# A change to a kernel

A Trainium2 kernel in raw Bass. Each change is traced through the code before it is run; then its result is given, and at the end why.

## The inputs

From the reference program:

~~~python
kernel_name = 'mk_gps_d1_gnn_r8_0d03de'
~~~

The reference program's inputs, by name, type and shape:

~~~text
x: float32 [6250, 256]
src: int32 [100000]
dst: int32 [100000]
L0_gnn_W1: float32 [256, 256]
L0_gnn_b1: float32 [256]
L0_gnn_W2: float32 [256, 256]
L0_gnn_b2: float32 [256]
L0_mix_kln_weight: float32 [8, 1, 32]
L0_mix_kln_bias: float32 [8, 1, 32]
L0_mix_vln_weight: float32 [8, 1, 32]
L0_mix_vln_bias: float32 [8, 1, 32]
L0_ffn_gate_w: float32 [256, 8]
L0_ffn_gate_b: float32 [8]
L0_ffn_w1: float32 [8, 256, 1024]
L0_ffn_b1: float32 [8, 1024]
L0_ffn_w2: float32 [8, 1024, 256]
L0_ffn_b2: float32 [8, 256]
~~~

## The kernel

This version passes the check below. Parts that the changes do not touch are left out, as marked.

~~~python
from contextlib import ExitStack
import concourse.bass as bass
from concourse import mybir
ALU = mybir.AluOpType
ACT = mybir.ActivationFunctionType
AX = mybir.AxisListType
F32 = mybir.dt.float32
F16 = mybir.dt.float16
BF16 = mybir.dt.bfloat16
I32 = mybir.dt.int32
U32 = mybir.dt.uint32
U16 = mybir.dt.uint16
ds = bass.ds
P = 128
N, D = 6250, 256
NB = -(-N // P)
LASTROWS = N - (NB - 1) * P
LD = 4
HD = 3
E = 100000
EP = 125
EC = E // EP
# ... lines 23 to 31 left out
GR = 16
RING = 2 * GR
GW = 544
SR, SB = 16, 8
AR = 4
KR = 8
LB = 4
CW = 2
CU = 16
AGW = D + 1
XO, RW = AGW, AGW + D + 1
NOROW = 1 << 20
LN_EPS, HEAD_EPS = 1e-5, 1e-5
def chunk_plan():
    plan, c0, t0 = [], 0, 0
    for cols in (352, 448):
        tiles = (cols * EP + NB * (P - 1)) // P
        tiles = -(-tiles // SB) * SB
        plan.append((c0, cols, t0, tiles))
        c0 += cols
        t0 += tiles
    assert c0 == EC
    return plan
CHUNKS = chunk_plan()
VSHARE = 3
TILES = sum(c[3] for c in CHUNKS)
WMAX = max(c[1] for c in CHUNKS)
TMAX = max(c[3] for c in CHUNKS)
B7 = 7
NQ = 7
assert TMAX <= 2 * WMAX and HD <= LD and NB % HD == 1 and NB % NQ == 0 and NB // NQ % 2 == 1 and CAPR >= TQ * (P + TM2) >= CAP and EP * EC == E and TMAX <= 512 and NB % B7 == 0
T0 = CHUNKS[0][3]
COLS0, COLS1 = CHUNKS[0][1], CHUNKS[1][1]
HEAD0, KV_AT = 1, 1 + NB // HD + 1
OWN0 = KV_AT
assert len(CHUNKS) == 2 and OWN0 * GR + 4 * NB < CHUNKS[1][3] and NB % LD == 1 and COLS1 % LB == 0
# ... lines 68 to 76 stand in the diff
    split = rank + NB + RB1
    sort = split + 5
    decode = sort + COLS1
    costs = [430] * NB + [8000] + [1100] * (NB + RB1) + [700] * 5 + ([1070] + [350] * (LB - 1)) * (COLS1 // LB) + [3000]
    assert len(costs) == decode + 1
    done, k, spent, total = [], 0, 0, sum(costs)
    for t in range(T0):
        while k < len(costs) and spent < total * (t + 1) // (T0 - RING):
# ... lines 85 to 87 left out
    assert done[-1] == len(costs)
    assert all(b - a < RB1 for a, b in zip(done, done[1:]) if rank <= a < split)
    return done, place, rank, sort, decode
SIDE, PLACE, RANK, SORT, DECODE = side_plan()
PLACE_AT = next(t for t in range(T0) if SIDE[t] > PLACE)
DECODE_AT = next(t for t in range(T0) if SIDE[t] > DECODE)
def side_by(t, first, n):
    return n if t >= T0 else min(max(SIDE[t] - first, 0), n) if t >= 0 else 0
def columns_by(t):
    return min(max(SIDE[t] - SORT, 0), COLS1) if t >= 0 else 0
def xcols(b):
    return ds(b * RW + XO, D)
def xblocks(XA, b, nb):
    return XA[:, ds(b * RW, nb * RW)].rearrange("p (j w) -> p j w", w=RW)[:, :, XO:XO + D]
def load_weights(eng, w1, w2, b2, f1, f2, fb2, e, s_w):
    eng.dma_start(w1[:, :].rearrange("p (k f) -> p k f", k=2),
                  f1[ds(e, 1), :, :].rearrange("a (k p) f -> p (a k) f", p=P)).then_inc(s_w, 16)
    eng.dma_start(w2[:, :].rearrange("p (f d) -> p f d", f=FT),
                  f2[ds(e, 1), :, :].rearrange("a (f p) d -> p (a f) d", p=P)).then_inc(s_w, 16)
    eng.dma_start(b2[:, :], fb2[ds(e, 1), :].partition_broadcast(P)).then_inc(s_w, 16)
class Tally:
    def __init__(self, sem):
        self.sem, self.base, self.i, self.k, self.j = sem, 0, 0, 0, 0
    def loop(self, i, k):
        self.base, self.i, self.k, self.j = self.base + self.j, i, k, 0
    def end(self, n):
        assert self.j == self.k, (self.sem, self.j, self.k)
# ... lines 115 to 118 left out
    def value(self, back=0):
# ... lines 120 to 126 left out
def build_program(nc, x, src, dst, w1t, w2t, gb1, gb2, kw, kb, vw, vb, gate_w, gate_b, f1, fb1, f2, fb2, out):
# ... lines 128 to 131 left out
    with ExitStack() as ctx:
        def sb(name, shape, dt):
            return ctx.enter_context(nc.sbuf_tensor(name, shape, dt))
        k = {
# ... lines 136 to 140 left out
            "parts": sb("parts", [P, 2], F32),
# ... lines 142 to 147 left out
            "w_0": sb("w_0", [P, GR * GW // 2], F32),
            "b2_0": sb("b2_0", [P, D], F32),
            "s_w0": ctx.enter_context(nc.semaphore("weights_0")),
            "psum": [ctx.enter_context(nc.psum_tensor(f"bank{i}", [P, 512], F32)) for i in range(8)],
            "zst": ctx.enter_context(nc.semaphore("expert_rows_zeroed")),
        }
        k["w1_0"], k["w2_0"] = k["w_0"][:, 0:2 * F], k["w_0"][:, 2 * F:2 * F + FT * D]
        with ExitStack() as c2:
            k["XA"] = c2.enter_context(nc.sbuf_tensor("XA", [P, NB * RW], F32))
# ... lines 157 to 162 left out
def edges(nc, ctx, kk, dram, x, src, dst, w1t, w2t, gb1, gb2, kw, kb, vw, vb, gate_w, gate_b):
    def sb(name, shape, dt):
        return ctx.enter_context(nc.sbuf_tensor(name, shape, dt))
    def sem(name):
        return ctx.enter_context(nc.semaphore(name))
    tab, buf = dram["tab"], dram["buf"]
    parts = kk["parts"]
    XA, ident, upper, upinc, ones, eps = (kk[n] for n in ("XA", "ident", "upper", "upinc", "ones", "eps"))
    W1, W2, brow, gw, gb = (kk[n] for n in ("W1", "W2", "brow", "gw", "gb"))
# ... lines 172 to 177 stand in the diff
    G2 = kk["w_0"][:, :].bitcast(F16)
    ones16 = sb("ones16", [P, 2], F16)
    zero16 = sb("zero16", [P, P], F16)
    zero32 = sb("zero32", [P, P], F32)
    iota_t = sb("iota_t", [P, TMAX], F16)
# ... lines 183 to 191 left out
    work = sb("work", [P, 8 * EC], BF16)
    srci = work[:, 0:2 * EC].bitcast(I32)
    dsti = work[:, 2 * EC:4 * EC].bitcast(I32)
    tmpi = work[:, 4 * EC:6 * EC].bitcast(I32)
    tmpj = work[:, 6 * EC:8 * EC].bitcast(I32)
    cen = work[:, 0:2 * LD * D].bitcast(F32)
    sqr = work[:, 2 * LD * D:4 * LD * D].bitcast(F32)
    KW = P + 1
    xs, xts = cen[:, 0:2 * D], cen[:, 2 * D:4 * D]
    kn = work[:, 4 * LD * D:4 * LD * D + 2 * LD * 2 * KW].bitcast(F32)
    blk = sb("blk", [P, EC], BF16)
    v1 = sb("v1", [P, EC], F32)
    v2 = sb("v2", [P, EC], F32)
    onesw = sb("onesw", [P, WMAX], BF16)
    cum = sb("cum", [P, 3 * WMAX], F32)
    pos = sb("pos", [P, WMAX], F32)
    tf = sb("tf", [P, WMAX], F32)
    iota_i = cum[:, 0:TMAX].bitcast(I32)
    posi = cum[:, 0:WMAX].bitcast(I32)
    tli = cum[:, WMAX:2 * WMAX].bitcast(I32)
# ... lines 212 to 214 left out
    before = sb("before", [P, P], BF16)
# ... lines 216 to 219 left out
    begin16 = cum[:, 2 * WMAX:2 * WMAX + WMAX // 2].bitcast(BF16)
    mcol = sb("mcol", [P, 4], F32)
    mcoli = sb("mcoli", [P, 4], I32)
# ... lines 223 to 229 stand in the diff
    DI = HT[:, :].bitcast(I32)
    idx = sb("idx", [P, TILES], I32)
# ... lines 232 to 239 stand in the diff
    lane16 = cum[:, 2 * WMAX:2 * WMAX + WMAX // 2].bitcast(F16)
    hs = sb("hs", [P, LD * HEADS], F32)
    hm = sb("hm", [P, LD * HEADS], F32)
# ... lines 243 to 247 left out
    s_v = sem("vector_steps")
    s_pad = sem("x_padding_zero")
    s_nrm = sem("ln_scale")
    s_stat, s_sd, s_xn, s_hi, s_lo = sem("ln_statistics"), sem("ln_std"), sem("xn_ready"), sem("high_part"), sem("low_part")
    s_tb = [sem("parts_stored_0"), sem("parts_stored_1")]
    s_tbc = sem("parts_read")
    s_mk, s_mu, s_bg, s_cp = sem("masks_made"), sem("masks_multiplied"), sem("begins_ready"), sem("places_copied")
# ... lines 255 to 261 stand in the diff
    s_cen, s_sq, s_ss, s_hstd, s_kn, s_kg = (sem(n) for n in (
        "heads_centred", "heads_squared", "heads_variance", "heads_std", "heads_normal", "heads_multiplied"))
    s_zero, s_agg = sem("zeros_ready"), sem("sums_zero")
# ... lines 265 to 268 left out
    s_w2s, s_w2n, s_w2m, s_w2r, s_parts = (sem(n) for n in (
        "w2_squared", "w2_norms", "w2_largest_norm", "w2_norm_root", "parts_scale"))
    s_tt, s_tc, s_tm = sem("table_x_transposed"), sem("table_x_t_copied"), sem("table_products")
    s_xr = [sem(f"x_again_{n}") for n in range(LD)]
    s_x0 = sem("x_added_again")
    s_past = sem("past_a_wait")
    block = ctx.enter_context(nc.Block())
    def masked(c, m):
        return mask[0:EP, m % B7 * WMAX:m % B7 * WMAX + CHUNKS[c][1]]
# ... lines 278 to 280 left out
    def _(sp):
# ... lines 282 to 284 left out
        sp.dma_start(XA[0:LASTROWS, xcols(NB - 1)], x[(NB - 1) * P:N, :]).then_inc(s_xl, 16)
        sp.sem_inc(s_x, 16)
        with sp.Fori(0, NB // (2 * LD)) as i:
            sp.wait_ge(s_x, i * 16 + 16)
            sp.dma_start(xblocks(XA, i * (2 * LD), 2 * LD),
                         x[ds(i * (2 * LD * P), 2 * LD * P), :].rearrange("(j p) d -> p j d", p=P)).then_inc(s_x, 16)
        sp.wait_ge(s_zero, 1)
        flat, zeros = buf.rearrange("r w -> (r w)").rearrange("(p n) -> p n", p=P), G[:, 0:GR * 2 * D].bitcast(F32)
        per, width = NX * CAPR * RW // P, GR * D
# ... lines 294 to 296 left out
        for n, row in enumerate((vw, vb)):
# ... lines 298 to 307 left out
    def _(pool):
        pool.iota(iota_i[:, :], [[1, TMAX]], base=0, channel_multiplier=0).then_inc(s_pc, 1)
# ... lines 310 to 313 left out
                           pattern=[[-1, P]], channel_multiplier=1).then_inc(s_pc, 1)
        pool.affine_select(out=upper[:, :], in_=ones[:, :], compare_op=ALU.is_gt, fill=0.0, base=0,
                           pattern=[[1, P]], channel_multiplier=-1).then_inc(s_pc, 1)
# ... lines 317 to 323 stand in the diff
            pool.dma_start(tab[rows, :].rearrange("(j p) d -> p j d", p=P),
                           TB[:, o:o + nb * 2 * D].rearrange("p (j d) -> p j d", j=nb)).then_inc(s_tb[h], 16)
        with pool.Fori(0, NB // (2 * LD)) as i:
            for h in range(2):
                store(h, LD, ds((i * 2 + h) * (LD * P), LD * P), i * 2 + (h + 1))
# ... lines 329 to 332 left out
        pool.memset(G[:, 0:GR * 2 * D].bitcast(F32), 0.0).then_inc(s_zero, 1)
        pool.memset(G2[:, 2 * D:GR * GW:GW], 1.0).then_inc(s_one, 1)
        pool.wait_ge(zst, 16 * -(-(NX * CAPR * RW // P) // (GR * D)))
        pool.memset(G[:, 2 * D:GR * GW:GW], 1.0).then_inc(s_one, 1)
        pool.wait_ge(s_one, 2)
        for t in range(TILES):
            if t in (0, T0):
# ... lines 340 to 346 left out
    def _(act):
# ... lines 348 to 350 left out
        act.dma_start(gw[:, :].rearrange("p (k o) -> p k o", k=2), gate_w.rearrange("(k p) o -> p k o", p=P)).then_inc(s_par, 16)
        act.dma_start(gb[:, :], gate_b.rearrange("(a n) -> a n", a=1).partition_broadcast(P)).then_inc(s_par, 16)
        for n, col in enumerate((kw, kb)):
# ... lines 354 to 359 stand in the diff
            act.activation(lnsd[:, h * LD:h * LD + nb], lnmv[:, 2 * h * LD + 1:2 * (h * LD + nb):2], ACT.Sqrt,
                           bias=eps[:, :]).then_inc(s_sd, 1)
        def normal(h, nb, b, k):
            act.wait_ge(s_nrm, k)
            for j in range(nb):
                q = h * LD + j
                ins = act.activation(XA[:, xcols(b + j)], XA[:, xcols(b + j)], ACT.Identity, bias=lnmr[:, q:q + 1],
                                     scale=lnrs[:, q:q + 1])
            ins.then_inc(s_xn, 1)
        def turned(g, nb):
            act.wait_ge(s_tt, g + 1)
            if g >= 2:
                act.wait_ge(s_tm, g - 1)
            act.activation(xT[g % 2][:, 0:nb * D], psV[g % 2][:, 0:nb * D], ACT.Copy).then_inc(s_tc, 1)
        def high(g, nb):
            u, d = g // 2, g % 2
            act.wait_ge(s_tm, g + 1)
            if u >= 2 and d == 0:
                act.wait_ge(s_tb[u % 2], 16 * (u // 2))
            o = (u % 2 * LD + 2 * d) * 2 * D
# ... lines 380 to 394 stand in the diff
                    act.wait_ge(s_parts, 1)
# ... lines 396 to 422 stand in the diff
            act.wait_ge(s_ss, m + 1)
            act.activation(hq[:, 0:nb * HEADS], hq[:, 0:nb * HEADS], ACT.Sqrt, scale=1.0 / (HC - 1)).then_inc(s_hstd, 1)
        with act.Fori(0, NB // HD) as m:
# ... lines 426 to 428 left out
        def own(b, h):
            act.wait_ge(s_xt, b + 1)
            act.activation(xs[:, h * D:(h + 1) * D], XA[:, xcols(b)], ACT.Copy).then_inc(s_xs, 1)
            act.wait_ge(s_xt, b + 3)
            act.wait_ge(s_xp, b + 1)
            act.activation(xts[:, h * D:(h + 1) * D], psV[h][:, 0:D], ACT.Copy).then_inc(s_xtc, 1)
# ... lines 435 to 437 left out
    def _(pe):
        pe.wait_ge(s_pc, 7)
        pe.wait_ge(s_dc, 2)
        pe.sem_inc(s_col, KR)
        pe.sem_inc(s_kg, 1)
        pe.sem_inc(s_xt, 2)
        pe.sem_inc(s_xp, 2)
        def turn(g, b, nb):
            if g % 2 == 0:
                pe.wait_ge(s_xn, g // 2 + 1)
            if g >= 2:
                pe.wait_ge(s_tc, g - 1)
            for j in range(nb):
                for k in range(2):
                    o = (b + j) * RW + XO + k * P
                    ins = pe.transpose(psV[g % 2][:, (2 * j + k) * P:(2 * j + k + 1) * P], XA[:, o:o + P], ident[:, :])
            ins.then_inc(s_tt, 1)
        def table(g, nb):
            pe.wait_ge(s_tc, g + 1)
            if g >= 4:
                pe.wait_ge(s_lo, g // 2 - 1)
            for j in range(nb):
                for k in range(2):
                    ins = pe.matmul(psM[g % 4][:, j * D:(j + 1) * D], xT[g % 2][:, (2 * j + k) * P:(2 * j + k + 1) * P],
                                    W2[:, k * D:(k + 1) * D], start=(k == 0), stop=(k == 1))
            ins.then_inc(s_tm, 1)
        def table_of(i, between):
            turn(4 * i, 8 * i, 2)
            for g in range(4 * i, 4 * i + 4):
                between(g % 4)
                if g < 4 * i + 3:
                    turn(g + 1, 2 * g + 2, 2)
                table(g, 2)
            between(4)
        def counted(c, b, pp):
            cols = CHUNKS[c][1]
# ... lines 474 to 477 left out
        def place(c, pq):
            tiles = CHUNKS[c][3]
            pe.wait_ge(s_mc, c + 1)
            pe.matmul(pq[0:SROWS, 0:1], ends[0:NB, :], mc16[0:NB, 0:1], start=True, stop=True).then_inc(s_ec, 1)
            pe.wait_ge(s_ge, c + 1)
            pe.matmul(pq[0:1, 0:tiles], ones16[0:NB, 0:1], ge[0:NB, 0:tiles], start=True, stop=True).then_inc(s_bk, 1)
        def ranked(c, b, ring):
            cols = CHUNKS[c][1]
# ... lines 486 to 490 left out
            if b >= len(ring):
                pe.wait_ge(s_cp, c * NB + b - len(ring) + 1)
            out = ring[b % len(ring)][0:EP, 0:cols]
            pe.matmul(out, before[0:EP, 0:EP], masked(c, m), start=True, stop=False)
            pe.matmul(out, of_row[0:SROWS, b:b + 1].to_broadcast([SROWS, EP]), begin16[0:SROWS, 0:cols],
# ... lines 496 to 503 stand in the diff
                                HT[0:EP, q * TMAX:q * TMAX + tiles], start=False, stop=False, skip_group_check=True)
# ... lines 505 to 511 stand in the diff
            if t == 0:
                pe.wait_ge(s_one, 2)
# ... lines 514 to 520 left out
            pe.matmul(psA[t % AR][:, 0:AGW], lhs, g[:, o + D:o + 2 * D + 1], start=True, stop=True)
            pe.matmul(psA[t % AR][:, 0:D], lhs, g[:, o:o + D], start=False, stop=True, skip_group_check=True).then_inc(s_tile, 1)
        pe.wait_ge(s_par, 16 * 9)
        pe.wait_ge(s_w2s, 1)
        for k in range(2):
# ... lines 526 to 555 stand in the diff
            if t == 0:
                pe.wait_ge(s_dec, 1)
            if t <= PLACE_AT:
                for k in range(side_by(t - 2, 0, NB), side_by(t - 1 if t < PLACE_AT else T0, 0, NB)):
                    counted(1, k, psV[0])
            if t == PLACE_AT:
                place(1, psV[1])
            for k in range(side_by(t - 2, RANK, NB), side_by(t - 1, RANK, NB)):
                ranked(1, k, (psV[0], psV[1], psG[0], psG[1]))
            if columns_by(t - 2) == 0 < columns_by(t - 1):
                pe.wait_ge(s_cp, 2 * NB)
                clear(1)
# ... lines 568 to 574 stand in the diff
        def products(m, pieces, last):
            for piece in pieces:
                j, h = piece // 2, piece % 2
                o = (j * 2 + h) * KW
                ins = pe.matmul(psG[h][:, 0:KW], kn[:, o:o + P], kn[:, o:o + KW], start=False, stop=False,
                                skip_group_check=True)
                if piece == last:
                    ins.then_inc(s_kg, 1)
        def own(b, part):
            h = b % 2
            if part == 0:
                pe.wait_ge(s_xs, b + 1)
                pe.wait_ge(s_xtc, b + 1)
                for n in range(2):
                    ins = pe.transpose(psV[h][:, n * P:(n + 1) * P], xs[:, h * D + n * P:h * D + (n + 1) * P], ident[:, :])
# ... lines 590 to 597 left out
        for h in range(2):
            pe.matmul(psG[h][:, 0:KW], zero32[:, :], W1[:, 0:KW], start=True, stop=False, skip_group_check=True)
        for t in range(T0, TILES):
            g, s = (t - T0) // GR, (t - T0) % GR
            if g == KV_AT and s == 0:
                for h in range(2):
                    ins = pe.matmul(psG[h][:, 0:KW], zero32[:, :], W1[:, 0:KW], start=False, stop=True,
                                    skip_group_check=True)
                ins.then_inc(s_kg, 1)
                for h in range(2):
                    pe.wait_ge(s_dg, h + 1)
                    pe.matmul(psV[0][:, h * P:(h + 1) * P], ones[:, :], kvw[:, (4 + h) * P:(5 + h) * P], start=True,
# ... lines 610 to 620 left out
    def _(v):
        step_count = Tally(s_v)
        step = step_count.add
        def wait(back=0):
            v.wait_ge(s_v, step_count.value(back))
# ... lines 626 to 632 stand in the diff
        v.wait_ge(s_pc, 7)
        v.tensor_copy(iota_t[:, :], iota_i[:, :])
        v.tensor_scalar(iota_1[:, :], iota_i[:, 0:P], 1.0, None, ALU.add)
# ... lines 636 to 642 left out
        wait()
        v.memset(to_row[:, NB - 1:NB], 1.0)
        v.memset(to_row[:, 64 + NB - 1:64 + NB], 1.0)
# ... lines 646 to 652 stand in the diff
        wait()
        v.tensor_copy(blk[0:EP, :], tmpi[0:EP, :])
        step(v.tensor_copy(v1[0:EP, :], tmpj[0:EP, :]))
# ... lines 656 to 659 left out
        step(v.tensor_scalar(v2[0:EP, :], tmpj[0:EP, :], 256.0, 1.0, ALU.mult, ALU.add))
        wait()
        step(v.tensor_tensor(v2[0:EP, :], v2[0:EP, :], tmpi[0:EP, :], ALU.add))
        wait()
        def stats(h, nb, at):
            for j in range(nb):
                q = h * LD + j
                step(v.bn_stats(lnst[:, 6 * q:6 * q + 6], XA[:, at(j)]))
            wait()
            v.sem_inc(s_past, 1)
# ... lines 670 to 673 left out
        def scale(h, nb, k):
# ... lines 675 to 677 left out
            v.scalar_tensor_tensor(out=lnmr[:, h * LD:h * LD + nb], in0=lnmv[:, 2 * h * LD:2 * (h * LD + nb):2],
                                   scalar=-1.0, in1=lnrs[:, h * LD:h * LD + nb], op0=ALU.mult, op1=ALU.mult).then_inc(s_nrm, 1)
        def low(h, nb, k):
            o = h * LD * 2 * D
            tb = TB[:, o:o + nb * 2 * D].rearrange("p (j d) -> p j d", j=nb)
            for d in range(-(-nb // 2)):
                w = min(2, nb - 2 * d)
                v.wait_ge(s_hi, k + d)
                ins = v.scalar_tensor_tensor(out=tb[:, 2 * d:2 * d + w, 0:D],
                                             in0=psM[2 * h + d][:, 0:w * D].rearrange("p (j d) -> p j d", j=w),
                                             scalar=parts[:, 0:1], in1=tb[:, 2 * d:2 * d + w, D:2 * D],
# ... lines 689 to 713 stand in the diff
        step(v.tensor_scalar(parts[:, 1:2], parts[:, 1:2], TINY, 1.0 / PARTS, ALU.max, ALU.mult))
        wait()
        v.reciprocal(parts[:, 0:1], parts[:, 1:2]).then_inc(s_parts, 1)
        def source_onehots(t):
            v.tensor_tensor(S[:, t % SR * P:(t % SR + SB) * P].rearrange("p (j n) -> p j n", n=P),
                            iota_1[:, :].unsqueeze(1).to_broadcast([P, SB, P]),
                            srcl[:, t:t + SB].unsqueeze(2).to_broadcast([P, SB, P]), ALU.is_equal).then_inc(s_S, 1)
        offsets = []
        def tile(t):
            if (t if t < T0 else t - T0) % GR == 0:
                many = min(GR, (T0 if t < T0 else TILES) - t)
                offsets[:] = nc.values_load_multi_w_load_instructions(
                    buck[0:1, t:t + many], engines=[mybir.EngineType.DVE], min_val=0, max_val=(NB - 1) * RW,
                    skip_runtime_bounds_check_because="the place step clamps the tiles' blocks to NB - 1")[1]
            if t in (0, T0):
                source_onehots(t)
            if t % SB == SB // 2 and t + SB // 2 not in (T0, TILES):
# ... lines 731 to 734 left out
            o = offsets[(t if t < T0 else t - T0) % GR]
            v.tensor_tensor(XA[:, ds(o, AGW)], XA[:, ds(o, AGW)], psA[t % AR][:, 0:AGW], ALU.add).then_inc(s_ev, 1)
        v.sem_inc(s_xtc, 2)
        v.sem_inc(s_xa, 2)
        v.memset(kn[:, P:LD * 2 * KW:KW], 1.0)
        def mask_of(c, m, b):
            c0, cols = CHUNKS[c][0:2]
            if m >= B7:
                v.wait_ge(s_mu, m - B7 + 1)
            v.tensor_scalar(masked(c, m), blk[0:EP, c0:c0 + cols], iota_b[0:EP, b:b + 1], None,
                            ALU.is_equal).then_inc(s_mk, 1)
        def place(c, pp, pq):
            _, cols, ch0, tiles = CHUNKS[c]
            R = SROWS
            v.wait_ge(s_mu, (2 * c + 1) * NB)
            step(v.tensor_tensor_scan(summed[0:R, 0:cols], onesw[0:R, 0:cols], pp[0:R, 0:cols], 0.0, ALU.mult, ALU.add))
            wait()
            step(v.tensor_scalar(mcoli[0:R, 0:1], summed[0:R, cols - 1:cols], float(P - 1), None, ALU.add))
            wait()
            step(v.tensor_scalar(mcoli[0:R, 1:2], mcoli[0:R, 0:1], 7, None, ALU.logical_shift_right))
            wait()
            v.tensor_copy(mc16[0:NB, 0:1], mcoli[0:NB, 1:2]).then_inc(s_mc, 1)
            step(v.tensor_copy(mcol[0:R, 0:1], mcoli[0:R, 1:2]))
            wait()
            v.wait_ge(s_ec, c + 1)
            step(v.tensor_scalar(mcol[0:R, 1:2], pq[0:R, 0:1], mcol[0:R, 0:1], float(P), ALU.subtract, ALU.mult))
            step(v.tensor_copy(mcol[0:NB, 2:3], pq[0:NB, 0:1]))
            wait()
            step(v.scalar_tensor_tensor(out=begins[0:R, 0:cols], in0=summed[0:R, 0:cols], scalar=mcol[0:R, 1:2],
                                        in1=pp[0:R, 0:cols], op0=ALU.add, op1=ALU.subtract))
            v.tensor_scalar(ge[0:NB, 0:tiles], iota_t[0:NB, 0:tiles], mcol[0:NB, 2:3], None, ALU.is_ge).then_inc(s_ge, 1)
            wait()
            step(v.tensor_copy(begin16[0:R, 0:cols], begins[0:R, 0:cols]))
            wait()
            v.tensor_tensor(begin16[64:R, 0:cols], begins[64:R, 0:cols], begin16[64:R, 0:cols],
                            ALU.subtract).then_inc(s_bg, 1)
            v.wait_ge(s_bk, c + 1)
            step(v.tensor_scalar(buck[0:1, ch0:ch0 + tiles], pq[0:1, 0:tiles], float(NB - 1), float(RW),
                                 ALU.min, ALU.mult))
            wait()
            v.sem_inc(s_pl, 1)
        def rank(c, r, ring):
            cols, n = CHUNKS[c][1], len(ring)
            m = (2 * c + 1) * NB + r
            if r < NB:
                if r >= B7:
                    v.wait_ge(s_cp, c * NB + r - B7 + 1)
                mask_of(c, m, r)
            if r >= n:
                b = r - n
                v.wait_ge(s_mu, m - n + 1)
                if b:
                    v.wait_ge(s_cp, c * NB + b)
                v.copy_predicated(pos[0:EP, 0:cols], masked(c, m - n).bitcast(U16),
                                  ring[b % n][0:EP, 0:cols]).then_inc(s_cp, 1)
        def split(cols, lane):
            wait()
            step(v.tensor_copy(posi[0:EP, 0:cols], pos[0:EP, 0:cols]))
            yield
            wait()
            step(v.tensor_scalar(tli[0:EP, 0:cols], posi[0:EP, 0:cols], 7, None, ALU.logical_shift_right))
            yield
            wait()
            step(v.tensor_copy(tf[0:EP, 0:cols], tli[0:EP, 0:cols]))
            yield
            wait()
            step(v.tensor_scalar(tli[0:EP, 0:cols], posi[0:EP, 0:cols], P - 1, None, ALU.bitwise_and))
            yield
            wait()
            step(v.tensor_copy(lane[0:EP, 0:cols], tli[0:EP, 0:cols]))
            wait()
            yield
        def decode(c):
# ... lines 808 to 815 stand in the diff
            wait()
            step(v.tensor_tensor(idx[:, ch0:ch0 + tiles], d, e, ALU.bitwise_or))
            step(v.tensor_scalar(a, b, 255, None, ALU.bitwise_and))
# ... lines 819 to 869 stand in the diff
            for b in range(NB):
                mask_of(1, 2 * NB + b, b)
                yield
            place(1, psV[0], psV[1])
            yield
            for r in range(NB + RB1):
                rank(1, r, (psV[0], psV[1], psG[0], psG[1]))
                yield
            v.wait_ge(s_cp, 2 * NB)
            yield from split(cols, lane16)
            for k in range(0, cols, LB):
                col = COLS0 + k
                q = col % KR
                v.wait_ge(s_col, col + LB)
                v.tensor_tensor(LH[0:EP, q * P:(q + LB) * P].rearrange("p (j n) -> p j n", n=P),
                                iota_t[0:EP, 0:P].unsqueeze(1).to_broadcast([EP, LB, P]),
                                lane16[0:EP, k:k + LB].unsqueeze(2).to_broadcast([EP, LB, P]),
                                ALU.is_equal).then_inc(s_lh, LB)
                for j in range(LB):
                    v.tensor_scalar(HT[0:EP, (q + j) * TMAX:(q + j) * TMAX + tiles], iota_t[0:EP, 0:tiles],
                                    tf[0:EP, k + j:k + j + 1], None, ALU.is_equal).then_inc(s_ht, 1)
# ... lines 891 to 894 left out
        v.wait_ge(s_agg, 1)
        for t in range(T0):
# ... lines 897 to 900 left out
        def heads(m, s, nb):
# ... lines 902 to 927 left out
            elif s == 8:
                wait()
                v.wait_ge(s_kg, m + 1)
                v.tensor_tensor(kn[:, 0:nb * 2 * KW].rearrange("p (k w) -> p k w", w=KW)[:, :, 0:P].rearrange(
                    "p k (g d) -> p k g d", d=HC), cen[:, w].rearrange("p (k g d) -> p k g d", d=HC, k=nb * 2),
                    hr[:, 0:nh].rearrange("p (k g) -> p k g", k=nb * 2).unsqueeze(3).to_broadcast(
                        [P, nb * 2, P // HC, HC]), ALU.mult).then_inc(s_kn, 1)
        def key_values():
# ... lines 936 to 939 left out
            for h in range(2):
                v.tensor_scalar(kvw[:, (4 + h) * P:(5 + h) * P], ident[:, :], psG[h][:, P:P + 1], None, ALU.mult).then_inc(s_dg, 1)
# ... lines 942 to 964 left out
        def own(b):
            v.wait_ge(s_xp, b + 3)
            v.tensor_tensor(XA[:, xcols(b)], XA[:, xcols(b)], psG[b % 2][:, 0:D], ALU.add).then_inc(s_xa, 1)
            v.wait_ge(s_xr[b % LD], 16 * (b // LD + 1))
            v.wait_ge(s_xa, b + 3)
            v.tensor_tensor(XA[:, xcols(b)], XA[:, xcols(b)], xr[b % LD], ALU.add).then_inc(s_x0, 1)
# ... lines 971 to 980 left out
def nodes(nc, ctx, kk, dram, f1, f2, fb2, out):
    def sb(name, shape, dt):
        return ctx.enter_context(nc.sbuf_tensor(name, shape, dt))
    def sem(name):
        return ctx.enter_context(nc.semaphore(name))
    XA, ident, ones, eps, gw, gb = (kk[n] for n in ("XA", "ident", "ones", "eps", "gw", "gb"))
# ... lines 987 to 1019 left out
    def _(sp):
        def store(t, nb):
            sp.dma_start(out[t * NQ * P:(t * NQ + nb) * P, :].rearrange("(j p) d -> p j d", p=P),
                         xblocks(XA, t * NQ, nb)).then_inc(s_xo, 16)
# ... lines 1024 to 1029 left out
        sp.dma_start(out[(NB - 1) * P:N, :], XA[0:LASTROWS, xcols(NB - 1)]).then_inc(s_xo, 16)
        sp.wait_ge(s_xo, 16 * (NT + 1))
    @block.scalar
    def _(act):
        for n in range(STEPS):
            t = batch(n, NORM)
            if t is not None:
                act.wait_ge(s_nv, t + 1)
                act.activation(nsd[:, :], nmv[:, 1:2 * NQ:2], ACT.Sqrt, bias=eps[:, :]).then_inc(s_ns, 1)
            m = blk(n, GATE)
            if m is not None:
# ... lines 1041 to 1044 left out
                act.activation(ut[:, g * D:(g + 1) * D], psU[g][:, 0:D], ACT.Copy).then_inc(s_ut, 1)
            m = blk(n, NORM)
            if m is not None:
                if m % NQ == 0:
                    act.wait_ge(s_nr, m // NQ + 1)
                act.activation(XA[:, m * RW:m * RW + D], XA[:, xcols(m)], ACT.Identity, bias=nmr[:, m % NQ:m % NQ + 1],
                               scale=nrs[:, m % NQ:m % NQ + 1]).then_inc(s_x2, 1)
# ... lines 1052 to 1084 left out
    def _(v):
        count = Tally(s_v)
        step = count.add
        def wait():
            v.wait_ge(s_v, count.value())
# ... lines 1090 to 1092 left out
        step(v.tensor_scalar(rcn[:, :], XA[:, D:NB * RW:RW], 1.0, kk["parts"][:, 0:1], ALU.max, ALU.mult))
# ... lines 1094 to 1100 left out
        def route(t, s):
            mine = slice(t * NQ, (t + 1) * NQ)
# ... lines 1103 to 1117 left out
            elif s == 6:
                v.tensor_tensor(g3(r1[:, :]), io8, wide(q[1][:, :]), ALU.is_equal).then_inc(s_oh, 1)
# ... lines 1120 to 1149 left out
            elif s == 19:
                v.tensor_scalar(sidx[:, mine], q[0][:, :], float(NX * CAPR), None, ALU.add).then_inc(s_sl, 1)
        for n in range(STEPS):
            t = batch(n, NORM)
            if t is not None:
# ... lines 1155 to 1157 left out
                v.scalar_tensor_tensor(out=nmr[:, :], in0=nmv[:, 0:2 * NQ:2], scalar=-1.0, in1=nrs[:, :],
                                       op0=ALU.mult, op1=ALU.mult).then_inc(s_nr, 1)
            m = blk(n, 0)
            if m is not None:
                v.scalar_tensor_tensor(out=XA[:, xcols(m)], in0=XA[:, m * RW:m * RW + D], scalar=rcn[:, m:m + 1],
                                       in1=XA[:, xcols(m)], op0=ALU.mult, op1=ALU.add).then_inc(s_x1, 1)
# ... lines 1164 to 1189 left out
def experts(nc, ctx, kk, dram, f1, fb1, f2, fb2, out):
    def sb(name, shape, dt):
        return ctx.enter_context(nc.sbuf_tensor(name, shape, dt))
    def sem(name):
        return ctx.enter_context(nc.semaphore(name))
# ... lines 1195 to 1282 left out
    def _(act):
        act.wait_ge(s_bt, 1)
        act.activation(b1c[:, :], bank[6][:, 0:NX * FT], ACT.Copy).then_inc(s_bc, 1)
# ... lines 1286 to 1304 left out
    def _(v):
        count = Tally(s_v)
        def step(ins):
            count.add(ins)
            v.wait_ge(s_v, count.value())
        step(v.memset(zr[:, :], 0.0))
        for n in range(HALVES):
# ... lines 1312 to 1337 left out
            v.sem_inc(s_fin, 1)
# ... lines 1339 to 1373 left out
~~~

## The check

Each version is built for the chip and then run in the instruction-level simulator with its race detector on. The run must end, and the outputs must be finite and agree with the reference within bounds. A version can fail by a data race, a semaphore race, a deadlock, NaN or inf, wrong values, a read of memory that it has not written, or a refusal by the build. The simulator fills memory that was never written with NaN and refuses most reads of bytes that still belong to an earlier tile.

## Change 1, to the kernel above

~~~diff
--- before.py
+++ after.py
@@ -68,9 +68,13 @@
 RB0, RB1 = 2, 4
 SROWS = 64 + NB
 PAIRS = NB // (2 * LD)
-COUNTS = (25, 24)
-RANKS = (12, 12, 12, 13)
-assert sum(COUNTS) == NB and sum(RANKS) == NB and len(COUNTS + RANKS) == PAIRS
+RANKS = (16, 17, 16)
+EARLY = len(RANKS) + 1
+GROUPS = 4 * PAIRS + 1
+assert sum(RANKS) == NB and EARLY < PAIRS and COLS0 % LB == 0
+def late_at(g):
+    return 3 + 5 * (g - 4 * EARLY)
+assert late_at(GROUPS - 1) + 5 < COLS0 // LB
 def side_plan():
     place = NB
     rank = place + 1
@@ -172,6 +176,7 @@
     bank = kk["psum"]
     psV, psP, psG, psQ = bank[2:4], bank[4], bank[5:7], bank[7]
     psA = [bank[0], bank[1], psP, psQ]
+    psS = [(psP, psQ), tuple(psV)]
     psM = [bank[0], bank[1], psG[0], psG[1]]
     zst = kk["zst"]
     G = sb("G", [P, GR * GW], F16)
@@ -223,7 +228,7 @@
     LH = sb("LH", [P, KR * P], F16)
     LV = sb("LV", [P, KR * 2 * P], F16)
     HT = sb("HT", [P, KR * TMAX], F16)
-    xT = [LV[:, n * 4 * D:(n + 1) * 4 * D].bitcast(F32) for n in range(2)]
+    xT = [work[:, n * 4 * D:(n + 1) * 4 * D].bitcast(F32) for n in range(2)]
     w2s = HT[:, 0:4 * D].bitcast(F32)
     xr = [sqr[:, n * D:(n + 1) * D] for n in range(LD)]
     ge = HT[:, 0:TMAX]
@@ -232,8 +237,6 @@
     srcl = sb("srcl", [P, TILES], F16)
     buck = sb("buck", [1, TILES], I32)
     S = sb("S", [P, SR * P], F16)
-    here = sb("here", [P, 3 * GR], F32)
-    posh, tfh, v1h = (here[:, n * GR:(n + 1) * GR] for n in range(3))
     hv = sb("hv", [P, 2 * 2], F32)
     hrow = cum[:, 0:2 * D]
     b2r = cum[:, 2 * D:3 * D]
@@ -255,7 +258,7 @@
     s_mc, s_ec, s_ge, s_bk = (sem(n) for n in ("tile_counts", "tile_ends", "tiles_past_ends", "tile_buckets"))
     s_lh, s_lv, s_ht, s_col, s_sx, s_dec = (sem(n) for n in (
         "lane_onehot", "lane_values", "tile_onehot", "columns_sorted", "sort_closed", "sort_read"))
-    s_posh = sem("places_at_hand")
+    s_z32 = sem("zero_column")
     s_g = [sem(f"gathered_{i}") for i in range(RING)]
     s_one, s_pl, s_late = sem("ring_ones"), sem("place_read"), sem("rows_loaded_late")
     s_S, s_tile, s_ev = sem("source_onehot"), sem("tile_summed"), sem("tile_added")
@@ -317,7 +320,6 @@
         pool.affine_select(out=upinc[:, :], in_=ones[:, :], compare_op=ALU.is_ge, fill=0.0, base=0,
                            pattern=[[1, P]], channel_multiplier=-1).then_inc(s_pc, 1)
         pool.iota(mi[:, 0:NB], [[P, NB]], base=1, channel_multiplier=1).then_inc(s_pc, 1)
-        pool.memset(XA[:, :].rearrange("p (b w) -> p b w", w=RW)[:, :, 0:AGW], 0.0).then_inc(s_agg, 1)
         def store(h, nb, rows, low):
             pool.wait_ge(s_lo, low)
             o = h * LD * 2 * D
@@ -354,6 +356,9 @@
             flat = col.rearrange("h a c -> (h a c)").rearrange("(k p a) -> k p a", k=2, a=1)
             for h in range(2):
                 act.dma_start(hv[:, 2 * h + n:2 * h + n + 1], flat[h]).then_inc(s_par, 16)
+        act.wait_ge(s_z32, 1)
+        act.activation(XA[:, :].rearrange("p (b w) -> p b w", w=RW)[:, :, 0:AGW],
+                       zero32[:, 0:1].unsqueeze(2).to_broadcast([P, NB, AGW]), ACT.Copy).then_inc(s_agg, 1)
         act.wait_ge(s_dc, 1)
         def std(h, nb, k):
             act.wait_ge(s_stat, k)
@@ -380,15 +385,12 @@
             act.activation(TB[:, o:o + nb * 2 * D].rearrange("p (j d) -> p j d", j=nb)[:, :, D:2 * D],
                            psM[g % 4][:, 0:nb * D].rearrange("p (j d) -> p j d", j=nb), ACT.Copy,
                            scale=parts[:, 0:1]).then_inc(s_hi, 1)
-        n = NB // (2 * LD)
-        for i in range(n):
+        def normals(i):
             for h in range(2):
                 std(h, LD, i * 2 + (h + 1))
             for h in range(2):
                 normal(h, LD, (i * 2 + h) * LD, i * 2 + (h + 1))
-            if i == 0:
-                act.wait_ge(s_w2m, 1)
-                act.activation(parts[:, 1:2], parts[:, 1:2], ACT.Sqrt).then_inc(s_w2r, 1)
+        def table_of(i):
             for g in range(4 * i, 4 * i + 4):
                 turned(g, 2)
                 if g == 0:
@@ -396,27 +398,42 @@
                 if g > 4 * i:
                     high(g - 1, 2)
             high(4 * i + 3, 2)
-        std(0, 1, 2 * n + 1)
-        normal(0, 1, NB - 1, 2 * n + 1)
-        turned(4 * n, 1)
-        high(4 * n, 1)
+        normals(0)
+        act.wait_ge(s_w2m, 1)
+        act.activation(parts[:, 1:2], parts[:, 1:2], ACT.Sqrt).then_inc(s_w2r, 1)
+        for i in range(1, EARLY):
+            normals(i)
+            table_of(i - 1)
+        for i in range(EARLY, PAIRS):
+            normals(i)
+        std(0, 1, 2 * PAIRS + 1)
+        normal(0, 1, NB - 1, 2 * PAIRS + 1)
+        table_of(EARLY - 1)
         act.wait_ge(s_pc, 7)
-        def values(i, k0, mine):
+        for col in range(COLS0):
+            for g in range(4 * EARLY, GROUPS):
+                if col == LB * (late_at(g) + 1):
+                    turned(g, 1 if g == GROUPS - 1 else 2)
+                if col == LB * (late_at(g) + 3):
+                    high(g, 1 if g == GROUPS - 1 else 2)
+            if col % LB == 0:
+                act.wait_ge(s_lh, col + LB)
+            q = col % KR
+            for n, v in enumerate((v1, v2)):
+                if n or col % VSHARE != VSHARE - 1:
+                    ins = act.activation(LV[0:EP, (2 * q + n) * P:(2 * q + n + 1) * P], LH[0:EP, q * P:(q + 1) * P],
+                                         ACT.Copy, scale=v[0:EP, col:col + 1])
+            ins.then_inc(s_lv, 1)
+        with act.Fori(0, COLS1 // CU) as i:
             for j in range(CU):
                 q = j % KR
-                col = i * CU + (k0 + j)
+                col = i * CU + (COLS0 + j)
                 if j % CW == 0:
                     act.wait_ge(s_lh, col + CW)
                 for n, v in enumerate((v1, v2)):
-                    if n == 0 and not mine(j):
-                        continue
                     ins = act.activation(LV[0:EP, (2 * q + n) * P:(2 * q + n + 1) * P], LH[0:EP, q * P:(q + 1) * P],
                                          ACT.Copy, scale=v[0:EP, ds(col, 1)])
                 ins.then_inc(s_lv, 1)
-        with act.Fori(0, COLS0 // CU) as i:
-            values(i, 0, lambda j: j % VSHARE != VSHARE - 1)
-        with act.Fori(0, COLS1 // CU) as i:
-            values(i, COLS0, lambda j: True)
         def heads(m, nb):
             act.wait_ge(s_cen, m + 1)
             act.activation(sqr[:, 0:nb * D], cen[:, 0:nb * D], ACT.Square).then_inc(s_sq, 1)
@@ -496,8 +513,14 @@
                       start=False, stop=True).then_inc(s_mu, 1)
         def clear(c):
             for n in range(2):
-                pe.matmul(psV[n][:, 0:CHUNKS[c][3]], zero16[0:EP, :], iota_t[0:EP, 0:CHUNKS[c][3]], start=True, stop=False,
+                pe.matmul(psS[c][n][:, 0:CHUNKS[c][3]], zero16[0:EP, :], iota_t[0:EP, 0:CHUNKS[c][3]], start=True, stop=False,
                           skip_group_check=True)
+        def column0(k):
+            q, tiles = k % KR, CHUNKS[0][3]
+            for n in range(2):
+                ins = pe.matmul(psS[0][n][:, 0:tiles], LV[0:EP, (2 * q + n) * P:(2 * q + n + 1) * P],
+                                HT[0:EP, q * TMAX:q * TMAX + tiles], start=False, stop=False, skip_group_check=True)
+            ins.then_inc(s_col, 1)
         def column(col, q, tiles):
             for n in range(2):
                 ins = pe.matmul(psV[n][:, 0:tiles], LV[0:EP, (2 * q + n) * P:(2 * q + n + 1) * P],
@@ -505,7 +528,7 @@
             ins.then_inc(s_col, 1)
         def close(c):
             for n in range(2):
-                ins = pe.matmul(psV[n][:, 0:CHUNKS[c][3]], zero16[0:EP, :], iota_t[0:EP, 0:CHUNKS[c][3]],
+                ins = pe.matmul(psS[c][n][:, 0:CHUNKS[c][3]], zero16[0:EP, :], iota_t[0:EP, 0:CHUNKS[c][3]],
                                 start=False, stop=True, skip_group_check=True)
             ins.then_inc(s_sx, 1)
         def sum_tile(t):
@@ -526,30 +549,30 @@
             ins = pe.matmul(psP[:, 0:D], ones[:, :], w2s[:, k * D:(k + 1) * D], start=(k == 0), stop=(k == 1))
         ins.then_inc(s_w2n, 1)
         def first_chunk(i, part):
-            if i < len(COUNTS):
-                b0, n = sum(COUNTS[:i]), COUNTS[i]
-                for b in range(b0 + n * part // 4, b0 + n * min(part + 1, 4) // 4):
+            if i == 0:
+                for b in range(NB * part // 5, NB * (part + 1) // 5):
                     counted(0, b, psP)
-                if i == len(COUNTS) - 1 and part == 4:
+                if part == 4:
                     place(0, psQ)
             else:
-                b0, n = sum(RANKS[:i - len(COUNTS)]), RANKS[i - len(COUNTS)]
+                b0, n = sum(RANKS[:i - 1]), RANKS[i - 1]
                 for b in range(b0 + n * part // 5, b0 + n * (part + 1) // 5):
                     ranked(0, b, (psP, psQ))
-        n = PAIRS
-        for i in range(n):
+        for i in range(EARLY):
             table_of(i, lambda part: first_chunk(i, part))
-        turn(4 * n, NB - 1, 1)
-        table(4 * n, 1)
-        pe.wait_ge(s_tc, 4 * n + 1)
+        pe.wait_ge(s_cp, NB)
         clear(0)
-        with pe.Fori(0, COLS0 // CU) as i:
-            for j in range(CU):
-                col = i * CU + j
-                if j % CW == 0:
-                    pe.wait_ge(s_lv, col + CW)
-                    pe.wait_ge(s_ht, col + (CW + GR))
-                column(col, j % KR, CHUNKS[0][3])
+        for col in range(COLS0):
+            for g in range(4 * EARLY, GROUPS):
+                nb = 1 if g == GROUPS - 1 else 2
+                if col == LB * late_at(g):
+                    turn(g, 2 * g, nb)
+                if col == LB * (late_at(g) + 2):
+                    table(g, nb)
+            if col % CW == 0:
+                pe.wait_ge(s_lv, col + CW)
+                pe.wait_ge(s_ht, col + CW)
+            column0(col)
         close(0)
         for t in range(T0):
             sum_tile(t)
@@ -568,7 +591,7 @@
             for k in range(columns_by(t - 2), columns_by(t - 1) if t < T0 - 1 else COLS1):
                 col = COLS0 + k
                 pe.wait_ge(s_lv, col + 1)
-                pe.wait_ge(s_ht, col + 1 + GR)
+                pe.wait_ge(s_ht, col + 1)
                 column(col, col % KR, CHUNKS[1][3])
                 if k == COLS1 - 1:
                     close(1)
@@ -626,7 +649,7 @@
         v.memset(eps[:, :], LN_EPS).then_inc(s_dc, 1)
         v.memset(XA[:, xcols(NB - 1)], 0.0).then_inc(s_pad, 1)
         v.memset(zero16[:, :], 0.0)
-        v.memset(zero32[:, :], 0.0)
+        v.memset(zero32[:, :], 0.0).then_inc(s_z32, 1)
         v.memset(ones16[:, :], 1.0)
         v.memset(onesw[:, :], 1.0)
         v.memset(pos[:, :], 0.0)
@@ -646,7 +669,6 @@
         v.tensor_copy(XA[:, RW - 1:NB * RW:RW], mi[:, 0:NB])
         v.tensor_scalar(kk["iota8"][:, :], iota_i[:, 0:NX], -1.0, float(NX), ALU.mult, ALU.add)
         v.memset(LH[:, :], 0.0).then_inc(s_dc, 1)
-        v.sem_inc(s_ht, GR)
         v.wait_ge(s_edge, 32)
         step(v.tensor_scalar(tmpi[0:EP, :], srci[0:EP, :], 7, None, ALU.logical_shift_right))
         step(v.tensor_scalar(tmpj[0:EP, :], dsti[0:EP, :], 3, None, ALU.logical_shift_right))
@@ -689,25 +711,27 @@
                                              op0=ALU.mult, op1=ALU.subtract)
             ins.then_inc(s_lo, 1)
         n = NB // (2 * LD)
-        def pair(i, back):
+        def lows(i):
+            for h in range(2):
+                low(h, LD, i * 4 + 2 * h + 1)
+        def pair(i, back=None):
             v.wait_ge(s_x, i * 16 + 32)
             for h in range(2):
                 stats(h, LD, lambda j: xcols(i * (2 * LD) + (h * LD + j)))
-            if back:
-                for h in range(2):
-                    low(h, LD, i * 4 + (2 * h - 3))
+            if back is not None:
+                lows(back)
+            if i:
+                v.wait_ge(s_xn, 2 * i)
             for h in range(2):
                 scale(h, LD, i * 2 + (h + 1))
         def last():
             v.wait_ge(s_xl, 16)
             stats(0, 1, lambda j: xcols(NB - 1))
+            v.wait_ge(s_xn, 2 * n)
             scale(0, 1, 2 * n + 1)
-            for h in range(2):
-                low(h, LD, 4 * (n - 1) + 2 * h + 1)
-            low(0, 1, 4 * n + 1)
         v.wait_ge(s_par, 16 * 9)
         v.tensor_tensor(w2s, W2[:, :], W2[:, :], ALU.mult).then_inc(s_w2s, 1)
-        pair(0, False)
+        pair(0)
         v.wait_ge(s_w2n, 1)
         v.tensor_reduce(parts[:, 1:2], psP[:, 0:D], AX.X, ALU.max).then_inc(s_w2m, 1)
         v.wait_ge(s_w2r, 1)
@@ -808,8 +832,8 @@
             _, cols, ch0, tiles = CHUNKS[c]
             v.wait_ge(s_sx, c + 1)
             a, b, d, e = (DI[:, n * TMAX:n * TMAX + tiles] for n in range(4))
-            v.tensor_copy(a, psV[0][:, 0:tiles])
-            step(v.tensor_copy(b, psV[1][:, 0:tiles]))
+            v.tensor_copy(a, psS[c][0][:, 0:tiles])
+            step(v.tensor_copy(b, psS[c][1][:, 0:tiles]))
             wait()
             v.tensor_scalar(d, a, 3, None, ALU.logical_shift_left)
             step(v.tensor_scalar(e, b, 8, None, ALU.logical_shift_right))
@@ -819,51 +843,44 @@
             wait()
             v.tensor_copy(srcl[:, ch0:ch0 + tiles], a).then_inc(s_dec, 1)
             v.wait_ge(s_dec, c + 1)
-        for i in range(PAIRS):
-            if i:
-                pair(i, True)
-            if i < len(COUNTS):
-                for b in range(sum(COUNTS[:i]), sum(COUNTS[:i + 1])):
-                    mask_of(0, b, b)
-                if i == 0:
-                    v.wait_ge(s_parts, 1)
-                if i == len(COUNTS) - 1:
-                    step(v.memset(mcoli[:, :], 0))
-                    place(0, psP, psQ)
-            else:
-                j = i - len(COUNTS)
-                for r in range(sum(RANKS[:j]), sum(RANKS[:j + 1])):
-                    rank(0, r, (psP, psQ))
+        pair(1)
+        for b in range(NB):
+            mask_of(0, b, b)
+        v.wait_ge(s_parts, 1)
+        step(v.memset(mcoli[:, :], 0))
+        place(0, psP, psQ)
+        for j, many in enumerate(RANKS):
+            pair(j + 2, j)
+            if j + 1 == len(RANKS):
+                for i in range(EARLY + 1, PAIRS):
+                    pair(i)
+                last()
+            for r in range(sum(RANKS[:j]), sum(RANKS[:j + 1])):
+                rank(0, r, (psP, psQ))
         for r in range(NB, NB + RB0):
             rank(0, r, (psP, psQ))
-        last()
         v.wait_ge(s_cp, NB)
         for _ in split(COLS0, pos):
             pass
-        def sort(i, tiles=T0, share=VSHARE):
-            v.wait_ge(s_ht, i * CU + GR)
-            v.tensor_copy(posh[0:EP, :], pos[0:EP, ds(i * CU, CU)])
-            v.tensor_copy(v1h[0:EP, :], v1[0:EP, ds(i * CU, CU)])
-            v.tensor_copy(tfh[0:EP, :], tf[0:EP, ds(i * CU, CU)]).then_inc(s_posh, 1)
-            v.wait_ge(s_posh, i + 1)
-            for j in range(0, CU, CW):
-                v.wait_ge(s_col, i * CU + (j + CW))
-                for n in range(j, j + CW):
-                    q = n % KR
-                    v.tensor_scalar(LH[0:EP, q * P:(q + 1) * P], iota_t[0:EP, 0:P],
-                                    posh[0:EP, n:n + 1], None, ALU.is_equal).then_inc(s_lh, 1)
-                for n in range(j, j + CW):
-                    if n % share != share - 1:
-                        continue
-                    q = n % KR
-                    v.tensor_scalar(LV[0:EP, 2 * q * P:(2 * q + 1) * P], iota_t[0:EP, 0:P],
-                                    posh[0:EP, n:n + 1], v1h[0:EP, n:n + 1], ALU.is_equal, ALU.mult)
-                for n in range(j, j + CW):
-                    q = n % KR
-                    v.tensor_scalar(HT[0:EP, q * TMAX:q * TMAX + tiles], iota_t[0:EP, 0:tiles],
-                                    tfh[0:EP, n:n + 1], None, ALU.is_equal).then_inc(s_ht, 1)
-        with v.Fori(0, COLS0 // CU) as i:
-            sort(i)
+        v.tensor_copy(lane16[0:EP, 0:COLS0], tli[0:EP, 0:COLS0]).then_inc(s_past, 1)
+        lows(EARLY - 1)
+        for k in range(0, COLS0, LB):
+            q, tiles = k % KR, CHUNKS[0][3]
+            for u in range(2 * EARLY, 2 * PAIRS + 1):
+                if k == LB * (late_at(min(2 * u + 1, GROUPS - 1)) + 5):
+                    low(u % 2, 1 if u == 2 * PAIRS else LD, 2 * u + 1)
+            v.wait_ge(s_col, k + LB)
+            v.tensor_tensor(LH[0:EP, q * P:(q + LB) * P].rearrange("p (j n) -> p j n", n=P),
+                            iota_t[0:EP, 0:P].unsqueeze(1).to_broadcast([EP, LB, P]),
+                            lane16[0:EP, k:k + LB].unsqueeze(2).to_broadcast([EP, LB, P]),
+                            ALU.is_equal).then_inc(s_lh, LB)
+            for j in range(LB):
+                c = k + j
+                if c % VSHARE == VSHARE - 1:
+                    v.tensor_scalar(LV[0:EP, 2 * (q + j) * P:(2 * (q + j) + 1) * P], iota_t[0:EP, 0:P],
+                                    pos[0:EP, c:c + 1], v1[0:EP, c:c + 1], ALU.is_equal, ALU.mult)
+                v.tensor_scalar(HT[0:EP, (q + j) * TMAX:(q + j) * TMAX + tiles], iota_t[0:EP, 0:tiles],
+                                tf[0:EP, c:c + 1], None, ALU.is_equal).then_inc(s_ht, 1)
         decode(0)
         def second_chunk():
             cols, tiles = COLS1, CHUNKS[1][3]
~~~

### Trace

1. The hunks in order.
   - Constants: `RANKS=(16,17,16)`, `EARLY=4`, `GROUPS=25`, `late_at`.
   - `psS`: chunk 0 sorts in banks 4 and 7, chunk 1 in banks 2 and 3.
   - `xT` moves from `LV` to `work`; `here` goes.
   - `s_posh` gives way to `s_z32`.
   - The zeroing of `XA` moves from pool to act.
   - Act: `normals`, `table_of`, an unrolled chunk 0 loop with late groups.
   - PE: `clear`, `column0`, `close`, `first_chunk`, late `turn`/`table`; `s_ht` thresholds lose `GR`.
   - Vector: `s_z32`, no `sem_inc(s_ht, GR)`, `lows`/`pair`/`last`, `decode` through `psS`, a new schedule, `lane16` for chunk 0, a new sort loop.

2. Constants. NB = 49, PAIRS = 6, 16+17+16 = 49, EARLY = 4 < 6, 352 % 4 = 0. `late_at(24)` = 3+5*8 = 43 and 48 < 88. The asserts hold.

3. `xT` in `work`. Each half is 1024 BF16, so `work[:, 0:2048]`, over `srci` and part of `dsti`. Does act overwrite edges still being read? `turned(0)` waits `s_tt`, PE's `turn(0)` waits `s_xn`, and that waits `s_nrm` from `scale`. Vector issues `scale` after the edge steps and their `wait()`. `cen` and `xs` are used only after the chunk 0 sort, whose columns follow the last `table`. Closed.

4. `XA` zeroing. Act waits `s_z32`, attached to the `zero32` memset. The input [P,1,1] broadcasts to [P,49,257], 12593 elements, under ScalarE's free-dimension limit of 64K. The output takes columns 0..256 of each block, disjoint from `xcols` at 257 and from column RW-1. `s_agg` still gets one increment. Legal and closed.

5. Statistics. `scale(i+1)` overwrites `lnrs`/`lnmr` that act's `normal(i)` reads. `v.wait_ge(s_xn, 2 * i)` covers it: 2 increments per pair, and 12 in `last`. `lnsd` is safe because act's next `std` follows a `normal` that waited `s_nrm`. Closed.

6. Early schedule, deadlock? Vector does pair(0), parts, pair(1), 49 masks, `place`. Act does normals(0), the root, normals(1), table_of(0). PE's `table(0)` needs `s_tc` 1, and act reaches it once pair(1) has scaled, before any mask. pair(2,0) needs `s_hi` 4, from act's table_of(0). PE's table_of(1) ranks 16 blocks; ranked(15) needs `s_cp` 14, and vector's r=15 copies block 13, the 14th. pair(3,1) needs `s_hi` 8, after those ranks. pair(4,2) needs `s_hi` 12; pair(5) and `last` need only act's normals, and act places table_of(3) after them. PE's `wait_ge(s_cp, NB)` is met by the r=49,50 trips. No cycle.

7. Late groups. For g=16, PE turns at col 12, act copies at 16, PE multiplies at 20, act stores high at 24. Vector's `low(0, LD, 17)` stands at k=4*(8+5)=52 and needs `s_hi` 18, from g=17 at act col 4*(8+3)=44. LH runs up to 8 columns ahead of PE, so each is reachable. `table(18)` needs `s_lo` 8, given by `lows(3)`; `table(20)` at col 100 needs 9, given by k=52. The last `low(0,1,25)` is at k=192. For u=8, `2*h+d` picks psM[0], the bank of g=16. No cycle.

8. PSUM. `clear(0)` starts groups in banks 4 and 7 after `s_cp` 49, so the ring reads are over. Late transposes use banks 2,3 and tables 0,1,5,6. `decode(0)` reads banks 4 and 7; `sum_tile(2)` writes bank 4 after PE's `wait_ge(s_dec, 1)` at t=0, and that increment follows both copies. Closed.

9. Ring slots. `s_col` starts at 8 by `pe.sem_inc(s_col, KR)`. At k=8 vector waits for 12, four columns done, so slots 0..3 are free. Vector's `LV` write precedes the same column's `HT` increment. PE waits `s_lv` and `s_ht` at col+2. The dropped `GR` offset goes with all printed thresholds. Closed.

10. `lane16`. The writer is `v.tensor_copy(lane16[0:EP, 0:COLS0], tli[0:EP, 0:COLS0]).then_inc(s_past, 1)`. `tli` is ready, since `split` ends in `wait()`. `begin16`, the same bytes, was last read by PE matmuls whose results passed `s_cp` 49. So the write itself is fine.
    The reader is `lane16[0:EP, k:k + LB]...` at k=0, on the same engine. Which wait orders it after the write? No printed `wait_ge(s_past, ...)` stands between them.

11. Search for an indirect order. `lows(3)` waits `s_hi` 13 to 16, from act's high(12) to high(15). These hang on PE tables, on `s_lo` up to 6 and on `s_tb` stores of earlier lows, all before the copy. `low` has no wait on vector's own semaphore. At k=0 the wait is `s_col >= 4` and at k=4 it is `s_col >= 8`, both met by PE's initial 8. Only k=8, needing 12, depends on a column that vector fed. So at k=0 and k=4 nothing orders the `lane16` read after its write.

12. Does program order suffice? The Trainium skill, on VectorE, says that the DRAIN does not make a same-engine read-after-write safe; a semaphore or one intervening DVE op removed the stale read in measurement. Here four `scalar_tensor_tensor` of `lows` intervene, so stale values on silicon are unlikely. A detector that goes by semaphore order sees no edge, however. The kernel's other vector reads of fresh vector data carry a wait: `v.wait_ge(s_parts, 1)` after 49 masks, and `v.wait_ge(s_dec, c + 1)`. Chunk 1's `split` ends its `lane16` write with `step` and `wait()`. The printed code thus leaves this read unordered.

13. Weighing. Schedule, banks, slots and bounds close. The one open place is the copy into `lane16`, counted on `s_past` with no wait on it, read at k=0 and k=4. It is unordered on every schedule, and would be reported as a race before any wrong value could surface. The remaining doubt is whether intervening vector instructions count as an order. The forecast is a data race on `lane16`.

Verdict before the run: it fails with a data race (chance of passing: 25 in 100).

### Result

The version failed with a data race.

~~~text
RaceCondition: Single-core race (core 0)
READ(cum) without proper synchronization with prior op WRITE(cum) which is DVE instruction #336, but this READ is only synchronized with DVE instructions through #335.
Prior Instruction I-13280 : DVE TensorCopy wait:S[vector_steps]>=85 out=[dt.float16@cum_set+1792:[[2688, 125], [1, 352]]] in=[dt.int32@cum_set+448:[[1344, 125], [1, 352]]]  update:S[past_a_wait]++1
Current Instruction I-13290 : DVE TensorTensor out=[dt.float16@LH_set:[[1024, 125], [1, 512]]] in=[dt.float16@iota_t_set:[[488, 125], [0, 4], [1, 128]], dt.float16@cum_set+1792:[[2688, 125], [1, 4], [0, 128]]] op=AluOpType.is_equal  update:S[lane_onehot]+=4
~~~

## Trying a fix

Step 10 found this fault: DVE instruction #336 is the `lane16` copy, I-13280, and I-13290 is the `LH` comparison at k=0, synchronized only through #335. Counting the copy with `step` and following it with `wait()`, as `split` does, supplies the order for k=0 and k=4.

~~~diff
--- before.py
+++ after.py
@@ -863,5 +863,6 @@
         for _ in split(COLS0, pos):
             pass
-        v.tensor_copy(lane16[0:EP, 0:COLS0], tli[0:EP, 0:COLS0]).then_inc(s_past, 1)
+        step(v.tensor_copy(lane16[0:EP, 0:COLS0], tli[0:EP, 0:COLS0]))
+        wait()
         lows(EARLY - 1)
         for k in range(0, COLS0, LB):
~~~

The copy now counts on `s_v`, and the vector engine waits for that count before `lows` and every `LH` comparison, so the reported read is ordered. The copy depends on nothing later, so no cycle arises, and `s_past` returns to its earlier total. `Tally` counts the extra step as it does others. The remaining risk is a second fault in the late groups or chunk 1, hidden by the stop; the recounted waits there hold. Chance of passing: 84 in 100.

The patched version passed the check.

The patch cures the fault: the compare now comes after a wait on the copy's own completion. The run confirms this in the simulator, with the late groups and chunk 1 passing too; the patched version was not run on a chip. Only the overlap of the copy's completion with `lows(EARLY - 1)` is given up. The rest of the change stands, and the printed code shows no other place to mend. The try's statement about `Tally` rests on its `add` and `value`, whose bodies are left out; the run gave no sign against it.

## Why change 1 failed

The deciding rule is the message's: a vector read needs a wait or an explicit drain that covers the earlier vector write, and program order does not count. In the passing kernel chunk 0 read `posh`, guarded by `v.wait_ge(s_posh, i + 1)`.

On a chip, the Trainium skill's VectorE page reports that one intervening DVE op removed the stale read in its measured cases. Four `scalar_tensor_tensor` intervene here, so harm is unlikely and mainly the checker objects; not run on a chip.

The trace in hindsight. Steps 10 and 11 decided it, and they hold. One clause of step 3 is false: the chunk 0 columns do not all follow the last `table`, since `table(24)` stands at col 180 inside that loop; only columns 180 to 351 follow it, which is still before `cen` and `xs` are used, so its conclusion stands. Step 13 left open whether intervening vector operations count as an order; the message settles that for the checker they do not, at k=0.

To carry over. When a change writes a buffer on VectorE and reads it there again, find an explicit drain, or a wait that covers an increment of that write or of a later vector compute instruction, directly or through another engine, and check that waits standing between are not already met by an initial credit, as `s_col` is here.
